# A change to a kernel

A Trainium2 kernel in raw Bass. Each change is traced through the code before it is run; then its result is given, and at the end why.

## The kernel

This version passes the check below. Parts that the changes do not touch are left out, as marked.

~~~python
import numpy as np
import concourse.bass as bass
# ... lines 3 to 8 stand in the diff
AX = mybir.AxisListType.X
P = 128
D = 128
J = 8
# ... lines 13 to 23 stand in the diff
RT = ((6, 17), (6,))
def program(nc, x, src, dst, ea, eps, We, be, W1, b1, bn_g, bn_b, bn_rm, bn_rv, W2, b2, ln_g, ln_b,
            Wm, Wself, out):
    N = x.shape[0]
    E = src.shape[0]
    G = -(-E // GE)
    PAIRS = G // 2
    assert G == 2 * PAIRS and N % (2 * CN) == 0
    DUP = G * GE - E
    CPAIRS = N // (2 * CN)
# ... lines 34 to 40 stand in the diff
        def sb(name, shape, dt=F32):
            return ctx.enter_context(nc.sbuf_tensor(name, shape, dt))
        def ps(name, shape):
            return ctx.enter_context(nc.psum_tensor(name, shape, F32))
        def sem(name):
            return ctx.enter_context(nc.semaphore(name))
        acc = sb("acc", [P, NPAD])
        iota = sb("iota", [P, NPAD])
        ident = sb("ident", [P, P])
# ... lines 50 to 62 left out
        rows = sb("rows", [P, 3, D])
        be_row = sb("be_row", [1, 3, D])
# ... lines 65 to 77 stand in the diff
        vmax = sb("vmax", [P, J])
        vmin = sb("vmin", [P, J])
        viol = sb("viol", [P, 4])
# ... lines 81 to 91 stand in the diff
        psM2 = ps("psM", [P, J, D])
# ... lines 93 to 99 stand in the diff
        s_wT = sem("s_wT")
        s_be = sem("s_be")
# ... lines 102 to 113 left out
        s_hot = sem("s_hot")
        s_seg = sem("s_seg")
        s_acc = sem("s_acc")
        s_chk = sem("s_chk")
        s_chkp = sem("s_chkp")
        s_flag = sem("s_flag")
# ... lines 120 to 126 left out
        g_z = [sem(f"g_z{l}") for l in range(2)]
        g_df = [sem(f"g_df{l}") for l in range(2)]
# ... lines 129 to 141 stand in the diff
        n_h1 = sem("n_h1")
        n_a1 = sem("n_a1")
        n_h2 = [sem(f"n_h2{l}") for l in range(2)]
        n_ch = [sem(f"n_ch{l}") for l in range(2)]
        n_sq = [sem(f"n_sq{l}") for l in range(2)]
        n_aT = sem("n_aT")
# ... lines 148 to 156 stand in the diff
        psN_node = psN[:, 0:TC, 0:NT]
        psM_node = psM2[0:NT, 0:TC, :]
        block = ctx.enter_context(nc.Block())
        def later(value):
            return not isinstance(value, int) or value > 0
        def edges(t, off):
            return t[bass.ds(off, GE)].rearrange("(p j) -> p j", j=J)
        def attrs(off):
            return ea[bass.ds(off, GE), :].rearrange("(p j) d -> p (j d)", j=J)
        def group_offset(i, b, last):
            return E - GE if last and b == 1 else i * (2 * GE) + b * GE
        def node_rows(t, c):
            return t[bass.ds(c * CN, CN), :].rearrange("(t p) d -> p t d", p=NT)
# ... lines 170 to 175 stand in the diff
            sp.dma_start(Ws_sb[:, :], Wself).then_inc(s_const, 16)
            for k, v in enumerate((b1, bn_g, bn_b, bn_rm, bn_rv)):
                sp.dma_start(cols[:, k:k + 1], v.rearrange("(p o) -> p o", o=1)).then_inc(s_const, 16)
            sp.dma_start(cols[:, 5:6], eps.rearrange("(a o) -> a o", o=1).broadcast_to([P, 1])).then_inc(s_const, 16)
            for k, v in enumerate((b2, ln_g, ln_b)):
                sp.dma_start(rows[:, k, :], v.rearrange("(o d) -> o d", o=1).broadcast_to([P, D])).then_inc(s_const, 16)
            sp.dma_start(be_row[:, 0, :], be.rearrange("(o d) -> o d", o=1)).then_inc(s_const, 16)
            sp.wait_ge(s_prep, 5)
            for k in range(3):
                sp.dma_start(be3[k:k + 1, :], be_part[0:1, k, :]).then_inc(s_be, 16)
            def load(i, b, last):
                off = group_offset(i, b, last)
# ... lines 188 to 195 stand in the diff
                    sp.wait_ge(s_tr[b], H * i)
                sp.dma_start(ea_sb[b][:, :, :].rearrange("p j d -> p (j d)"), attrs(off)).then_inc(s_ea[b], 16)
            for b in range(2):
                load(0, b, False)
            with sp.Fori(1, PAIRS - 1) as i:
                for b in range(2):
                    load(i, b, False)
            for b in range(2):
                load(PAIRS - 1, b, True)
            def general_loads(l, sp_off, g):
                if later(g * NW):
                    sp.wait_ge(g_acc[l], g * NW)
                sp.dma_start(srci[0][:, :], edges(src, sp_off)).then_inc(g_in[l], 16)
                sp.dma_start(dsti[0][:, :], edges(dst, sp_off)).then_inc(g_in[l], 16)
# ... lines 210 to 217 stand in the diff
                        general_loads(l, g * GE, g)
                    general_loads(l, E - GE, G - 1)
            general(0)
            def nodes(l, source, target):
                sp.wait_ge(s_done[l], 1)
                def step(i):
                    for b in range(2):
                        c = i * 2 + b
                        if later(16 * i):
                            sp.wait_ge(n_out[l][b], 16 * i)
                        sp.dma_start(xc[b][:, :, :], node_rows(source, c)).then_inc(n_x[l][b], 16)
                    for b in range(2):
                        c = i * 2 + b
                        sp.wait_ge(n_ch[l], c * CH[l] + CH[l])
                        sp.dma_start(node_rows(target, c), oc[b][:, :, :]).then_inc(n_out[l][b], 16)
                step(0)
                with sp.Fori(1, CPAIRS) as i:
                    step(i)
# ... lines 236 to 257 stand in the diff
        def _(pool):
# ... lines 259 to 270 stand in the diff
                for j in range(J):
                    pool.indirect_dma_start(rows_[:, j, :], None, table,
                                            bass.IndirectOffsetOnAxis(ap=idx[:, j:j + 1], axis=0)).then_inc(signal, 16)
            def group(i, b):
                pool.wait_ge(s_ix[b], 16 * i + 16)
                if later(H * i):
                    pool.wait_ge(s_pre[b], H * i)
                gather(x[:, :], srci[b], xg[b], s_xg[b])
            for b in range(2):
                group(0, b)
            with pool.Fori(1, PAIRS) as i:
# ... lines 282 to 289 stand in the diff
                        if later(g * NW):
                            pool.wait_ge(g_acc[l], g * NW)
                        gather(table, srci[0], xg[0], g_xg[l])
                    group(0)
# ... lines 294 to 327 stand in the diff
                for b in range(2):
                    group(i, b)
            act.wait_ge(s_flag, 1)
            v = act.value_load(flag[0:1, 0:1], min_val=0, max_val=1)
            with act.If(v == 1):
                def general_group(g):
                    for h in range(H):
                        act.wait_ge(g_tr, g * H + (h + 1))
# ... lines 336 to 346 left out
            def step(c):
# ... lines 348 to 352 left out
                for k in range(2):
                    act.wait_ge(n_ch[0], c * CH[0] + SQ[0][k])
                    nc.scalar.activation(z[:, 1, :, :], z[:, 0, :, :], ACT.Square).then_inc(n_sq[0], 1)
                    act.wait_ge(n_ch[0], c * CH[0] + RT[0][k])
                    nc.scalar.activation(st[:, 4, :], st[:, 3, :], ACT.Sqrt).then_inc(n_sq[0], 1)
# ... lines 358 to 363 stand in the diff
                    act.wait_ge(n_h2[1], c)
                nc.scalar.copy(aT[:, :, :], psN_node).then_inc(n_aT, 1)
                act.wait_ge(n_ch[1], c * CH[1] + SQ[1][0])
                nc.scalar.activation(z[:, 1, :, :], z[:, 0, :, :], ACT.Square).then_inc(n_sq[1], 1)
                act.wait_ge(n_ch[1], c * CH[1] + RT[1][0])
                nc.scalar.activation(st[:, 4, :], st[:, 3, :], ACT.Sqrt).then_inc(n_sq[1], 1)
            step(0)
            with act.Fori(1, 2 * CPAIRS) as c:
# ... lines 372 to 378 stand in the diff
            n = [0]
            def prep(ins):
                n[0] += 1
                ins.then_inc(s_prep, 1)
# ... lines 383 to 388 left out
            prep(nc.vector.tensor_scalar(one_eps[:, :], cols[:, 5:6], 1.0, None, ALU.add))
            prep(nc.vector.tensor_scalar(bn_t[:, 0:1], cols[:, 4:5], EPS, None, ALU.add))
            dve.wait_ge(s_bn, 1)
            prep(nc.vector.reciprocal(bn_t[:, 2:3], bn_t[:, 1:2]))
            prep(nc.vector.tensor_mul(bn_scale[:, :], bn_t[:, 2:3], cols[:, 1:2]))
# ... lines 394 to 405 stand in the diff
                return dve.value_load(idx[0:1, 0:1], min_val=0, max_val=N - 1)
            def masked(where, signal):
                nc.vector.tensor_mul(relm[:, 0, :], where, keep[:, :]).then_inc(signal, 1)
                dve.wait_ge(signal, 1)
# ... lines 410 to 415 stand in the diff
                base = base_of(dsti[b])
                if later(g):
                    dve.wait_ge(s_hot, g)
                nc.vector.tensor_scalar(rel[:, :], dsti[b][:, :], iota[:, bass.ds(base, 1)], None,
                                        ALU.subtract).then_inc(s_rel, 1)
                dve.wait_ge(s_rel, g * 3 + 1)
# ... lines 422 to 432 stand in the diff
                for h in range(H):
# ... lines 434 to 444 stand in the diff
                for b in range(2):
# ... lines 446 to 451 stand in the diff
                ins.then_inc(s_chk, 1)
                dve.wait_ge(s_chk, k[0])
            chk(nc.vector.tensor_reduce(viol[:, 0:1], vmax[:, :], axis=AX, op=ALU.max))
            chk(nc.vector.tensor_reduce(viol[:, 1:2], vmin[:, :], axis=AX, op=ALU.min))
# ... lines 456 to 462 stand in the diff
                dve.wait_ge(g_in[l], g * (48 - 16 * l) + (48 - 16 * l))
                if later(g * NW):
                    dve.wait_ge(g_acc[l], g * NW)
                nc.vector.tensor_copy(dstf[:, 0, :], dsti[0][:, :]).then_inc(g_df[l], 1)
                dve.wait_ge(g_df[l], g + 1)
                where = masked(dstf[:, 0, :], g_mask[l]) if last else dstf[:, 0, :]
                if l == 0:
                    dve.wait_ge(g_xg[l], g * (16 * J) + 16 * J)
                    if later(g * H):
                        dve.wait_ge(g_msg, g * H)
                    for h in range(H):
                        dve.wait_ge(g_mm, g * H + (h + 1))
                        nc.vector.tensor_add(pre[h][:, :, :], psM[h][:, :, :],
                                             xg[0][:, h * JH:(h + 1) * JH, :]).then_inc(g_pre, 1)
                dve.sem_inc(s_through, 1)
                with dve.Fori(0, NW) as w:
                    nc.vector.tensor_tensor(whot[:, :, :], where.unsqueeze(2).broadcast_to([P, J, WW]),
                                            iota[:, bass.ds(w * WW, WW)].unsqueeze(1).broadcast_to([P, J, WW]),
                                            ALU.is_equal).then_inc(g_hot[l], 1)
                    dve.wait_ge(g_seg[l], g * NW + w + 1)
                    nc.vector.tensor_add(acc[:, bass.ds(w * WW, WW)], acc[:, bass.ds(w * WW, WW)],
# ... lines 484 to 491 stand in the diff
                    general_group(l, 0, False)
                    with dve.Fori(1, G - 1) as g:
                        general_group(l, g, False)
                    general_group(l, G - 1, True)
                    dve.wait_ge(g_acc[l], G * NW)
# ... lines 497 to 502 stand in the diff
                    k[0] += 1
                    ins.then_inc(n_ch[l], 1)
                    dve.wait_ge(n_ch[l], c * CH[l] + k[0])
# ... lines 506 to 509 left out
            def norm(l, c, link, slot, which, result):
                link(nc.vector.tensor_reduce(st[:, 0, :], z[:, slot, :, :], axis=AX, op=ALU.add))
                link(nc.vector.tensor_scalar(st[:, 1, :], st[:, 0, :], 1.0 / D, None, ALU.mult))
                at = link(nc.vector.tensor_sub(z[:, 0, :, :], z[:, slot, :, :], per_row(1)))
# ... lines 514 to 516 left out
                at = link(nc.vector.tensor_scalar(st[:, 3, :], st[:, 2, :], 1.0 / D, EPS, ALU.mult, ALU.add))
# ... lines 518 to 523 left out
            def step(i):
                for b in range(2):
# ... lines 526 to 535 left out
                    if later(c * CH[0]):
                        dve.wait_ge(n_ch[0], c * CH[0])
# ... lines 538 to 542 left out
                    link(nc.vector.scalar_tensor_tensor(out=z[:, 3, :, :], in0=z[:, 2, :, :], scalar=0.0,
# ... lines 544 to 583 stand in the diff
                for b in range(2):
# ... lines 585 to 588 left out
                    nc.vector.tensor_copy(hT[:, :, :], acc[:, bass.ds(c * CN, CN)].rearrange(
                        "d (t n) -> d t n", t=TC)).then_inc(n_hT[1], 1)
                    dve.wait_ge(n_h2[1], c + 1)
                    if later(c * CH[1]):
                        dve.wait_ge(n_ch[1], c * CH[1])
# ... lines 594 to 596 left out
                    norm(1, c, link, 2, 0, oc[b][:, :, :])
            step(0)
            with dve.Fori(1, CPAIRS) as i:
                step(i)
# ... lines 601 to 612 stand in the diff
                        ins = nc.tensor.transpose(psT[h][:, j, :], ea_sb[b][:, h * JH + j, :], ident[:, :])
                    ins.then_inc(signal, 1)
            def project(h, signal):
                nc.tensor.matmul(psM[h][:, :, :], ones3[:, :], be3[:, :].unsqueeze(1).broadcast_to([3, JH, D]),
                                 start=True, stop=False)
                for j in range(JH):
                    ins = nc.tensor.matmul(psM[h][:, j, :], eaT[h][:, j, :], WeT[:, :], start=False,
                                           stop=j == JH - 1)
                ins.then_inc(signal, 1)
            def group(i, b):
                g = i * 2 + b
                pe.wait_ge(s_ea[b], 32 * i + 32)
# ... lines 625 to 635 stand in the diff
                for h in range(H):
                    pe.wait_ge(s_msg, g * 2 + (h + 1))
                    for j in range(JH):
                        ins = nc.tensor.matmul(psA[0][:, 0:W], msg[h][:, j, :], hot[:, h * JH + j, :],
                                               start=h + j == 0, stop=h * JH + j == J - 1)
                ins.then_inc(s_seg, 1)
            for b in range(2):
                group(0, b)
# ... lines 644 to 654 stand in the diff
                            pe.wait_ge(g_in[l], g * 48 + 48)
                            if later(g * H):
                                pe.wait_ge(g_eaT, g * H)
                            transpose_group(0, g_tr)
                            if later(g * H):
                                pe.wait_ge(g_pre, g * H)
                            for h in range(H):
                                pe.wait_ge(g_eaT, g * H + (h + 1))
# ... lines 663 to 667 left out
                        with pe.Fori(0, NW) as w:
                            pe.wait_ge(g_hot[l], g * NW + w + 1)
                            for j in range(J):
                                rows_ = msg[j // JH][:, j % JH, :] if l == 0 else xg[0][:, j, :]
                                ins = nc.tensor.matmul(psA[0][:, :], rows_, whot[:, j, :], start=j == 0,
# ... lines 673 to 678 left out
            def step(i):
                for b in range(2):
# ... lines 681 to 684 left out
                    for t in range(TC):
                        ins = nc.tensor.transpose(psN[:, t, 0:NT], xc[b][:, t, :], ident[0:NT, 0:NT])
# ... lines 687 to 690 left out
                    for t in range(TC):
                        ins = nc.tensor.matmul(psT2[:, t, 0:NT], W1T[:, :], hT[:, t, :], start=True, stop=True)
                    ins.then_inc(n_h1, 1)
                    pe.wait_ge(n_a1, c + 1)
                    if later(c * CH[0]):
                        pe.wait_ge(n_ch[0], c * CH[0])
                    for t in range(TC):
                        ins = nc.tensor.matmul(psM2[0:NT, t, :], aT[:, t, :], W2T[:, :], start=True, stop=True)
                    ins.then_inc(n_h2[0], 1)
# ... lines 700 to 720 stand in the diff
                    c = i * 2 + b
# ... lines 722 to 724 left out
                    for t in range(TC):
                        ins = nc.tensor.transpose(psN[:, t, 0:NT], xc[b][:, t, :], ident[0:NT, 0:NT])
                    ins.then_inc(n_xT[1], 1)
# ... lines 728 to 731 left out
                    for t in range(TC):
                        nc.tensor.matmul(psM2[0:NT, t, :], hT[:, t, :], Wm_sb[:, :], start=True, stop=False)
                        ins = nc.tensor.matmul(psM2[0:NT, t, :], aT[:, t, :], Ws_sb[:, :], start=False, stop=True)
# ... lines 735 to 757 left out
~~~

## The check

Each version is built for the chip and then run in the instruction-level simulator with its race detector on. The run must end, and the outputs must be finite and agree with the reference within bounds. A version can fail by a data race, a semaphore race, a deadlock, NaN or inf, wrong values, a read of memory that it has not written, or a refusal by the build. The simulator fills memory that was never written with NaN and refuses most reads of bytes that still belong to an earlier tile.

## Change 1, to the kernel above

~~~diff
--- before.py
+++ after.py
@@ -3,6 +3,7 @@
 from concourse import mybir
 F32 = mybir.dt.float32
 BF16 = mybir.dt.bfloat16
+F16 = mybir.dt.float16
 I32 = mybir.dt.int32
 ALU = mybir.AluOpType
 ACT = mybir.ActivationFunctionType
@@ -13,11 +14,21 @@
 H = 2
 JH = J // H
 GE = P * J
-W = 64
+W = 40
 WW = 512
 NT = 125
 TC = 5
 CN = NT * TC
+QN = 8
+QT = 4
+QG = 4
+HN = 50
+CB = HN * QN
+GW = QG * QN
+DG = 10
+HP = 10
+NP_ = HN // HP
+ROUND = 12582912.0
 EPS = 1e-5
 CH = (19, 8)
 SQ = ((4, 15), (4,))
@@ -34,7 +45,16 @@
     NW = -(-N // WW)
     NPAD = NW * WW
     assert NPAD >= N + W
+    KT = E // P
+    KREM = E - KT * P
+    KC = -(-(KT + 1) // P)
+    KPAD = KC * P
+    KFULL = KT // P
+    NQ = QG * G
+    DC = 10
+    assert HN * NT == N and DC * CN == N and DC * 2 * DG * GW >= N and NQ * QN >= N and KREM > 0
     x2_dram = nc.dram_tensor("x2_rows", (N, D), F32, kind="Internal").ap()
+    counts = nc.dram_tensor("counts", (G, P, HN * GW), F16, kind="Internal").ap()
     from contextlib import ExitStack
     ctx = ExitStack()
     with ctx:
@@ -65,13 +85,52 @@
         be_part = sb("be_part", [1, 3, D], BF16)
         be3 = sb("be3", [3, D], BF16)
         ones3 = sb("ones3", [3, P], BF16)
-        ea_sb = [sb(f"ea{b}", [P, J, D]) for b in range(2)]
+        reg = sb("reg", [P, 5760])
+        Rh = [reg[:, n * 800:(n + 1) * 800].bitcast(BF16).rearrange("p (t c) -> p t c", t=QT) for n in range(2)]
+        cbuf = [reg[:, 1600 + b * 800:2400 + b * 800].bitcast(F16).rearrange("p (t n) -> p t n", t=HN)
+                for b in range(2)]
+        Lh = [reg[:, 3200 + n * 256:3456 + n * 256].bitcast(BF16).rearrange("p (t c) -> p t c", t=QT)
+              for n in range(2)]
+        ea_sb = [reg[:, 3712 + b * 1024:4736 + b * 1024].rearrange("p (j d) -> p j d", j=J) for b in range(2)]
+        z = reg[0:NT, 0:2560].rearrange("p (s t d) -> p s t d", s=4, t=TC)
+        rest = reg[0:NT, 2560:3840].rearrange("p (s t d) -> p s t d", s=2, t=TC)
+        hT = reg[:, 3840:4465].rearrange("p (t n) -> p t n", t=TC)
+        aT = reg[:, 4480:5105].rearrange("p (t n) -> p t n", t=TC)
         srci = [sb(f"srci{b}", [P, J], I32) for b in range(2)]
         dsti = [sb(f"dsti{b}", [P, J], I32) for b in range(2)]
         xg = [sb(f"xg{b}", [P, J, D]) for b in range(2)]
-        eaT = [sb(f"eaT{h}", [P, JH, P]) for h in range(H)]
-        pre = [sb(f"pre{h}", [P, JH, D]) for h in range(H)]
-        msg = [sb(f"msg{h}", [P, JH, D]) for h in range(H)]
+        mix = sb("mix", [P, 9600])
+        parts = mix[0:NT, :].bitcast(BF16).rearrange("p (s t d) -> p s t d", s=3, t=HN)
+        lo_all = mix[:, 0:KPAD]
+        kk_all = mix[:, KPAD:2 * KPAD]
+        bq_all = mix[:, 2 * KPAD:3 * KPAD]
+        at = 3 * KPAD
+        eaT = [mix[:, at + h * 512:at + h * 512 + 512].rearrange("p (j e) -> p j e", j=JH) for h in range(H)]
+        at += 1024
+        pre = [mix[:, at + h * 512:at + h * 512 + 512].rearrange("p (j e) -> p j e", j=JH) for h in range(H)]
+        at += 1024
+        msg = [mix[:, at + h * 512:at + h * 512 + 512].rearrange("p (j e) -> p j e", j=JH) for h in range(H)]
+        assert at + 1024 <= 9600
+        big = sb("big", [P, 12800])
+        drow = big[:, 0:KPAD]
+        srow = big[:, KPAD:2 * KPAD]
+        drow_i, srow_i = drow.bitcast(I32), srow.bitcast(I32)
+        drow_f = big[:, 2 * KPAD:3 * KPAD]
+        srow_f = big[:, 3 * KPAD:4 * KPAD]
+        iota8 = big[:, 4 * KPAD:4 * KPAD + NQ]
+        below = big[:, 4 * KPAD + NQ:4 * KPAD + NQ + KC * NQ // 2].bitcast(BF16).rearrange("p (c q) -> p c q", c=KC)
+        assert 4 * KPAD + NQ + KC * NQ // 2 <= 12800
+        piece = [big[:, k * 1600:(k + 1) * 1600].bitcast(F16).rearrange("p (g t n) -> p g t n", g=DG, t=HP)
+                 for k in range(NP_)]
+        whot = big[:, 0:J * WW].rearrange("p (j w) -> p j w", j=J)
+        ones_col = sb("ones_col", [P, 1], BF16)
+        starts = sb("starts", [1, NQ], I32)
+        starts_f = sb("starts_f", [1, NQ])
+        tab = sb("tab", [P, CB], F16)
+        tab0 = sb("tab0", [P, P], F16)
+        key = [sb(f"key{n}", [P, 2, QT]) for n in range(2)]
+        found = sb("found", [P, QT])
+        fcol = sb("fcol", [P, 2])
         rel = sb("rel", [P, J])
         relm = sb("relm", [P, 2, J])
         hot = sb("hot", [P, J, W])
@@ -81,11 +140,7 @@
         flag_f = sb("flag_f", [1, 2])
         flag = sb("flag", [1, 1], I32)
         dstf = sb("dstf", [P, 2, J])
-        whot = sb("whot", [P, J, WW])
         xc = [sb(f"xc{b}", [NT, TC, D]) for b in range(2)]
-        hT = sb("hT", [P, TC, NT])
-        aT = sb("aT", [P, TC, NT])
-        z = sb("z", [NT, 4, TC, D])
         st = sb("st", [NT, 12, TC])
         oc = [sb(f"oc{b}", [NT, TC, D]) for b in range(2)]
         psT2 = ps("psT", [P, J, P])
@@ -93,7 +148,10 @@
         psT = [psT2[:, h * JH:(h + 1) * JH, :] for h in range(H)]
         psM = [psM2[:, h * JH:(h + 1) * JH, :] for h in range(H)]
         psA = [ps(f"psA{b}", [P, WW]) for b in range(2)]
-        psN = ps("psN", [P, 8, D])
+        psC2 = ps("psC", [P, 8, D])
+        psN = psC2
+        psC = [psC2[:, 4 * n:4 * n + 4, :].rearrange("p a b -> p (a b)")[:, 0:CB] for n in range(2)]
+        psS = [psM2[0:1, 4 * n:4 * n + 4, :].rearrange("p a b -> p (a b)")[:, 0:NQ // 2] for n in range(2)]
         s_const = sem("s_const")
         s_ioc = sem("s_ioc")
         s_prep = sem("s_prep")
@@ -129,13 +187,26 @@
         g_hot = [sem(f"g_hot{l}") for l in range(2)]
         g_seg = [sem(f"g_seg{l}") for l in range(2)]
         g_acc = [sem(f"g_acc{l}") for l in range(2)]
-        t_ix = [sem(f"t_ix{b}") for b in range(2)]
-        t_xg = [sem(f"t_xg{b}") for b in range(2)]
-        t_ld = sem("t_ld")
-        t_rel = sem("t_rel")
-        t_hot = sem("t_hot")
-        t_seg = [sem(f"t_seg{b}") for b in range(2)]
-        t_acc = sem("t_acc")
+        e_clr = sem("e_clr")
+        e_row = sem("e_row")
+        e_f = sem("e_f")
+        e_tr = sem("e_tr")
+        e_cp = sem("e_cp")
+        e_nm = sem("e_nm")
+        e_bl = sem("e_bl")
+        e_cnt = sem("e_cnt")
+        e_st = sem("e_st")
+        c_key = sem("c_key")
+        c_hot = sem("c_hot")
+        c_mm = sem("c_mm")
+        c_ev = sem("c_ev")
+        c_st = [sem(f"c_st{b}") for b in range(2)]
+        p_sp = sem("p_sp")
+        p_ld = [sem(f"p_ld{k}") for k in range(NP_)]
+        p_us = sem("p_us")
+        p_ev = sem("p_ev")
+        flag2 = sb("flag2", [1, 1], I32)
+        s_flag2 = sem("s_flag2")
         n_x = [[sem(f"n_x{l}{b}") for b in range(2)] for l in range(2)]
         n_xT = [sem(f"n_xT{l}") for l in range(2)]
         n_hT = [sem(f"n_hT{l}") for l in range(2)]
@@ -148,9 +219,7 @@
         n_out = [[sem(f"n_out{l}{b}") for b in range(2)] for l in range(2)]
         s_through = sem("s_through")
         s_acc0 = sem("s_acc0")
-        t_acc0 = sem("t_acc0")
         s_mask = sem("s_mask")
-        t_mask = sem("t_mask")
         g_mask = [sem(f"g_mask{l}") for l in range(2)]
         s_done = [sem(f"s_done{l}") for l in range(2)]
         psT_node = psT2[:, 0:TC, 0:NT]
@@ -170,6 +239,15 @@
         SMALL = 3 + 2 + 6 + 3 + 1
         @block.sync
         def _(sp):
+            sp.wait_ge(e_clr, 2)
+            cut = KFULL * P * P
+            for rows_i, t in ((drow_i, dst), (srow_i, src)):
+                sp.dma_start(rows_i[:, 0:KFULL * P].rearrange("p (c e) -> p c e", c=KFULL),
+                             t[0:cut].rearrange("(c p e) -> p c e", p=P, e=P)).then_inc(e_row, 16)
+                sp.dma_start(rows_i[0:KT - KFULL * P, KFULL * P:KPAD],
+                             t[cut:KT * P].rearrange("(p e) -> p e", e=P)).then_inc(e_row, 16)
+                sp.dma_start(rows_i[KT - KFULL * P:KT - KFULL * P + 1, KFULL * P:KFULL * P + KREM],
+                             t[KT * P:E].rearrange("(o e) -> o e", o=1)).then_inc(e_row, 16)
             for k, w in enumerate((We, W1, W2)):
                 sp.dma_start(wrow[:, k, :], w).then_inc(s_const, 16)
             sp.dma_start(Wm_sb[:, :], Wm).then_inc(s_const, 16)
@@ -188,8 +266,8 @@
                 if later(16 * J * i):
                     sp.wait_ge(s_xg[b], 16 * J * i)
                 sp.sem_inc(s_through, 1)
-                if later(2 * i):
-                    sp.wait_ge(s_acc, 2 * i)
+                if later(2 * i + b - 1):
+                    sp.wait_ge(s_acc, 2 * i + b - 1)
                 sp.dma_start(srci[b][:, :], edges(src, off)).then_inc(s_ix[b], 16)
                 sp.dma_start(dsti[b][:, :], edges(dst, off)).then_inc(s_ea[b], 16)
                 if later(H * i):
@@ -210,8 +288,8 @@
                 if l == 0:
                     sp.dma_start(ea_sb[0][:, :, :].rearrange("p j d -> p (j d)"), attrs(sp_off)).then_inc(g_in[l], 16)
             def general(l):
-                sp.wait_ge(s_flag, 1)
-                v = sp.value_load(flag[0:1, 0:1], min_val=0, max_val=1)
+                sp.wait_ge((s_flag, s_flag2)[l], 1)
+                v = sp.value_load((flag, flag2)[l][0:1, 0:1], min_val=0, max_val=1)
                 with sp.If(v == 1):
                     general_loads(l, 0, 0)
                     with sp.Fori(1, G - 1) as g:
@@ -236,22 +314,20 @@
                 for b in range(2):
                     sp.wait_ge(n_out[l][b], 16 * CPAIRS)
             nodes(0, x, x2_dram)
-            def load2(i, b, last):
-                off = group_offset(i, b, last)
-                if later(16 * J * i):
-                    sp.wait_ge(t_xg[b], 16 * J * i)
-                sp.sem_inc(s_through, 1)
-                if later(2 * i):
-                    sp.wait_ge(t_acc, 2 * i)
-                sp.dma_start(srci[b][:, :], edges(src, off)).then_inc(t_ix[b], 16)
-                sp.dma_start(dsti[b][:, :], edges(dst, off)).then_inc(t_ix[b], 16)
             for b in range(2):
-                load2(0, b, False)
-            with sp.Fori(1, PAIRS - 1) as i:
-                for b in range(2):
-                    load2(i, b, False)
-            for b in range(2):
-                load2(PAIRS - 1, b, True)
+                sp.wait_ge(c_st[b], 16 * PAIRS)
+            def dense_loads(c):
+                for h in range(2):
+                    for k in range(NP_):
+                        if later(c * (2 * NP_) + (h * NP_ + k - NP_ + 1)):
+                            sp.wait_ge(p_us, c * (2 * NP_) + (h * NP_ + k - NP_ + 1))
+                        sp.dma_start(piece[k][:, :, :, :],
+                                     counts[bass.ds(c * (2 * DG) + h * DG, DG), :, k * HP * GW:(k + 1) * HP * GW]
+                                     .rearrange("g p (t n) -> p g t n", t=HP)).then_inc(p_ld[k], 16)
+            dense_loads(0)
+            with sp.Fori(1, DC) as c:
+                dense_loads(c)
+            sp.wait_ge(p_ev, 2 * DC)
             general(1)
             nodes(1, x2_dram, out)
         @block.gpsimd
@@ -259,12 +335,19 @@
             pool.memset(ident[:, :], 0.0).then_inc(s_ioc, 1)
             pool.memset(keep[:, :], 1.0).then_inc(s_ioc, 1)
             pool.memset(ones3[:, :], 1.0).then_inc(s_ioc, 1)
-            pool.wait_ge(s_ioc, 3)
+            pool.memset(ones_col[:, :], 1.0).then_inc(s_ioc, 1)
+            pool.wait_ge(s_ioc, 4)
             pool.affine_select(out=ident[:, :], in_=ident[:, :], compare_op=ALU.not_equal, fill=1.0, base=0,
                                pattern=[[-1, P]], channel_multiplier=1).then_inc(s_ioc, 1)
             pool.affine_select(out=keep[:, :], in_=keep[:, :], compare_op=ALU.is_ge, fill=0.0, base=-DUP,
                                pattern=[[1, J]], channel_multiplier=J).then_inc(s_ioc, 1)
             pool.iota(iota[:, :], [[1, NPAD]], base=0, channel_multiplier=0,
+                      allow_small_or_imprecise_dtypes=True).then_inc(s_ioc, 1)
+            pool.iota(iota8, [[QN, NQ]], base=0, channel_multiplier=0,
+                      allow_small_or_imprecise_dtypes=True).then_inc(s_ioc, 1)
+            pool.iota(tab[:, :], [[1, CB]], base=1, channel_multiplier=0,
+                      allow_small_or_imprecise_dtypes=True).then_inc(s_ioc, 1)
+            pool.iota(tab0[:, :], [[1, P]], base=0, channel_multiplier=0,
                       allow_small_or_imprecise_dtypes=True).then_inc(s_ioc, 1)
             def gather(table, idx, rows_, signal):
                 pool.sem_inc(s_through, 1)
@@ -282,8 +365,8 @@
                 for b in range(2):
                     group(i, b)
             def general(l, table):
-                pool.wait_ge(s_flag, 1)
-                v = pool.value_load(flag[0:1, 0:1], min_val=0, max_val=1)
+                pool.wait_ge((s_flag, s_flag2)[l], 1)
+                v = pool.value_load((flag, flag2)[l][0:1, 0:1], min_val=0, max_val=1)
                 with pool.If(v == 1):
                     def group(g):
                         pool.wait_ge(g_in[l], g * (48 - 16 * l) + (48 - 16 * l))
@@ -294,34 +377,57 @@
                     with pool.Fori(1, G) as g:
                         group(g)
             general(0, x[:, :])
+            def split(i):
+                for b in range(2):
+                    c = i * 2 + b
+                    pool.wait_ge(n_ch[0], c * CH[0] + CH[0])
+                    part = [parts[:, k, bass.ds(c * TC, TC), :] for k in range(3)]
+                    pool.tensor_copy(part[0], oc[b][:, :, :]).then_inc(p_sp, 1)
+                    pool.wait_ge(p_sp, c * 5 + 1)
+                    pool.tensor_sub(rest[:, 0, :, :], oc[b][:, :, :], part[0]).then_inc(p_sp, 1)
+                    pool.wait_ge(p_sp, c * 5 + 2)
+                    pool.tensor_copy(part[1], rest[:, 0, :, :]).then_inc(p_sp, 1)
+                    pool.wait_ge(p_sp, c * 5 + 3)
+                    pool.tensor_sub(rest[:, 1, :, :], rest[:, 0, :, :], part[1]).then_inc(p_sp, 1)
+                    pool.wait_ge(p_sp, c * 5 + 4)
+                    pool.tensor_copy(part[2], rest[:, 1, :, :]).then_inc(p_sp, 1)
+            split(0)
+            with pool.Fori(1, CPAIRS) as i:
+                split(i)
             for b in range(2):
                 pool.wait_ge(n_out[0][b], 16 * CPAIRS)
-            def group2(i, b):
-                pool.wait_ge(t_ix[b], 32 * i + 32)
-                if later(i):
-                    pool.wait_ge(t_seg[b], i)
-                gather(x2_dram[:, :], srci[b], xg[b], t_xg[b])
-            for b in range(2):
-                group2(0, b)
-            with pool.Fori(1, PAIRS) as i:
-                for b in range(2):
-                    group2(i, b)
             general(1, x2_dram[:, :])
         @block.scalar
         def _(act):
+            for n_, (out_, ps_) in enumerate(((srow[:, 0:J * P], psT2[:, :, :]),
+                                              (srow[:, J * P:KPAD], psC2[:, 0:KC - J, :]),
+                                              (drow[:, 0:J * P], psM2[:, :, :]),
+                                              (drow[:, J * P:KPAD], psT2[:, 0:KC - J, :]))):
+                act.wait_ge(e_tr, n_ + 1)
+                nc.scalar.copy(out_.rearrange("p (c e) -> p c e", e=P), ps_).then_inc(e_cp, 1)
             act.wait_ge(s_prep, 7)
             nc.scalar.activation(bn_t[:, 1:2], bn_t[:, 0:1], ACT.Sqrt).then_inc(s_bn, 1)
             def group(i, b):
+                g = i * 2 + b
                 for h in range(H):
                     act.wait_ge(s_tr[b], H * i + h + 1)
                     if later(4 * i + 2 * b):
                         act.wait_ge(s_mm, 4 * i + 2 * b)
                     nc.scalar.copy(eaT[h][:, :, :], psT[h][:, :, :]).then_inc(s_eaT, 1)
+                if later(16 * i):
+                    act.wait_ge(c_st[b], 16 * i)
+                for q in range(QG):
+                    act.wait_ge(c_mm, g * QG + (q + 1))
+                    nc.scalar.copy(cbuf[b][:, :, q * QN:(q + 1) * QN],
+                                   psC[q % 2].rearrange("p (t n) -> p t n", t=HN)).then_inc(c_ev, 1)
                 for h in range(H):
                     act.wait_ge(s_pre[b], H * i + h + 1)
                     if later(2 * i + b):
                         act.wait_ge(s_seg, 2 * i + b)
                     nc.scalar.activation(msg[h][:, :, :], pre[h][:, :, :], ACT.Relu).then_inc(s_msg, 1)
+                act.wait_ge(c_ev, g * QG + QG)
+                act.dma_start(counts[bass.ds(g, 1), :, :].rearrange("g p f -> (g p) f"),
+                              cbuf[b][:, :, :].rearrange("p t n -> p (t n)")).then_inc(c_st[b], 16)
             for b in range(2):
                 group(0, b)
             with act.Fori(1, PAIRS) as i:
@@ -358,6 +464,14 @@
             step(0)
             with act.Fori(1, 2 * CPAIRS) as c:
                 step(c)
+            def dense(c):
+                for h in range(2):
+                    act.wait_ge(p_us, c * (2 * NP_) + NP_ * (h + 1))
+                    nc.scalar.copy(acc[:, bass.ds(c * (2 * DG * GW) + h * DG * GW, DG * GW)],
+                                   psA[h][:, 0:DG * GW]).then_inc(p_ev, 1)
+            dense(0)
+            with act.Fori(1, DC) as c:
+                dense(c)
             def step(c):
                 act.wait_ge(n_xT[1], c + 1)
                 if later(c):
@@ -372,7 +486,10 @@
                 step(c)
         @block.vector
         def _(dve):
+            nc.vector.memset(drow_i, -1).then_inc(e_clr, 1)
+            nc.vector.memset(srow_i, -1).then_inc(e_clr, 1)
             nc.vector.memset(acc[:, :], 0.0).then_inc(s_acc0, 1)
+            nc.vector.memset(found[:, :], 0.0).then_inc(s_acc0, 1)
             nc.vector.memset(vmax[:, :], 0.0).then_inc(s_acc0, 1)
             nc.vector.memset(vmin[:, :], 0.0).then_inc(s_acc0, 1)
             dve.wait_ge(s_const, 16 * SMALL)
@@ -394,12 +511,69 @@
             prep(nc.vector.tensor_sub(bn_t[:, 3:4], cols[:, 0:1], cols[:, 3:4]))
             prep(nc.vector.scalar_tensor_tensor(out=bn_bias[:, :], in0=bn_t[:, 3:4], scalar=bn_scale[:, :],
                                                 in1=cols[:, 2:3], op0=ALU.mult, op1=ALU.add))
-            dve.wait_ge(s_ioc, 6)
+            dve.wait_ge(s_ioc, 10)
             prep(nc.vector.tensor_scalar(keep1[:, :], keep[:, :], -1.0, None, ALU.add))
             dve.wait_ge(s_wT, 1)
             for k, t in enumerate((WeT, W1T, W2T)):
                 nc.vector.tensor_copy(t[:, :], psT[0][:, k, :]).then_inc(s_ready, 1)
-            dve.wait_ge(s_acc0, 3)
+            dve.wait_ge(s_acc0, 4)
+            dve.wait_ge(e_row, 96)
+            nc.vector.tensor_copy(srow_f, srow_i).then_inc(e_f, 1)
+            nc.vector.tensor_copy(drow_f, drow_i).then_inc(e_f, 1)
+            dve.wait_ge(e_f, 2)
+            dve.wait_ge(s_ioc, 10)
+            for c in range(KC):
+                nc.vector.tensor_scalar(below[:, c, :], iota8, drow_f[:, c * P:c * P + 1], None,
+                                        ALU.is_gt).then_inc(e_bl, 1)
+            m = [0]
+            def number(ins):
+                m[0] += 1
+                ins.then_inc(e_nm, 1)
+                dve.wait_ge(e_nm, m[0])
+            dve.wait_ge(e_cp, 2)
+            number(nc.vector.tensor_scalar(lo_all, srow, 1.0 / NT, 0.5 / NT - 0.5, ALU.mult, ALU.add))
+            number(nc.vector.tensor_scalar(kk_all, lo_all, ROUND, None, ALU.add))
+            number(nc.vector.tensor_scalar(kk_all, kk_all, -ROUND, None, ALU.add))
+            number(nc.vector.scalar_tensor_tensor(out=lo_all, in0=kk_all, scalar=-float(NT), in1=srow,
+                                                  op0=ALU.mult, op1=ALU.add))
+            dve.wait_ge(e_cp, 4)
+            number(nc.vector.tensor_scalar(srow, drow, 1.0 / QN, 0.5 / QN - 0.5, ALU.mult, ALU.add))
+            number(nc.vector.tensor_scalar(srow, srow, ROUND, None, ALU.add))
+            number(nc.vector.tensor_scalar(bq_all, srow, -ROUND, None, ALU.add))
+            number(nc.vector.scalar_tensor_tensor(out=drow, in0=bq_all, scalar=-float(QN), in1=drow,
+                                                  op0=ALU.mult, op1=ALU.add))
+            number(nc.vector.scalar_tensor_tensor(out=kk_all, in0=kk_all, scalar=float(QN), in1=drow,
+                                                  op0=ALU.mult, op1=ALU.add))
+            number(nc.vector.tensor_scalar(kk_all, kk_all, 1.0, None, ALU.add))
+            dve.wait_ge(e_cnt, 1)
+            for n_ in range(2):
+                nc.vector.tensor_scalar(starts_f[:, n_ * (NQ // 2):(n_ + 1) * (NQ // 2)], psS[n_],
+                                        -float(KPAD - KT), 0.0, ALU.add, ALU.max).then_inc(e_st, 1)
+            dve.wait_ge(e_st, 2)
+            nc.vector.tensor_scalar(starts[:, :], starts_f[:, :], float(KT + 1 - QT), None,
+                                    ALU.min).then_inc(e_st, 1)
+            dve.wait_ge(e_st, 3)
+            def block(g, q):
+                n_ = q % 2
+                dve.sem_inc(s_through, 1)
+                first = dve.value_load(starts[0:1, bass.ds(g * QG + q, 1)], min_val=0, max_val=KT + 1 - QT)
+                if later(g * QG + (q - 1)):
+                    dve.wait_ge(c_mm, g * QG + (q - 1))
+                    dve.wait_ge(c_hot, g * QG + (q - 1))
+                nc.vector.tensor_copy(key[n_][:, 0, :], lo_all[:, bass.ds(first, QT)]).then_inc(c_key, 1)
+                nc.vector.scalar_tensor_tensor(out=key[n_][:, 1, :], in0=bq_all[:, bass.ds(first, QT)],
+                                               scalar=iota[:, bass.ds(g * QG + q, 1)],
+                                               in1=kk_all[:, bass.ds(first, QT)],
+                                               op0=ALU.is_equal, op1=ALU.mult).then_inc(c_key, 1)
+                dve.wait_ge(c_key, g * (3 * QG) + (3 * q + 2))
+                nc.vector.scalar_tensor_tensor(out=found[:, :], in0=key[n_][:, 1, :], scalar=1.0, in1=found[:, :],
+                                               op0=ALU.min, op1=ALU.add).then_inc(c_key, 1)
+                for t in range(QT):
+                    nc.vector.tensor_scalar(Lh[n_][:, t, :], tab0[:, :], key[n_][:, 0, t:t + 1], None, ALU.is_equal)
+                    ins = nc.vector.tensor_scalar(Rh[n_][:, t, :], tab[:, :], key[n_][:, 1, t:t + 1], None,
+                                                  ALU.is_equal)
+                ins.then_inc(c_hot, 1)
+                dve.wait_ge(c_key, g * (3 * QG) + (3 * q + 3))
             hot_in1 = iota[:, 0:W].unsqueeze(1).broadcast_to([P, J, W])
             def base_of(idx):
                 dve.sem_inc(s_through, 1)
@@ -410,6 +584,13 @@
                 nc.vector.tensor_add(relm[:, 1, :], relm[:, 0, :], keep1[:, :]).then_inc(signal, 1)
                 dve.wait_ge(signal, 2)
                 return relm[:, 1, :]
+            def add(g, b):
+                base = base_of(dsti[b])
+                dve.wait_ge(s_seg, g + 1)
+                if later(g):
+                    dve.wait_ge(s_acc, g)
+                nc.vector.tensor_add(acc[:, bass.ds(base, W)], acc[:, bass.ds(base, W)],
+                                     psA[0][:, 0:W]).then_inc(s_acc, 1)
             def group(i, b, last):
                 g = i * 2 + b
                 dve.wait_ge(s_ea[b], 32 * i + 32)
@@ -422,11 +603,14 @@
                 nc.vector.tensor_tensor(vmax[:, :], vmax[:, :], rel[:, :], ALU.max).then_inc(s_rel, 1)
                 nc.vector.tensor_tensor(vmin[:, :], vmin[:, :], rel[:, :], ALU.min).then_inc(s_rel, 1)
                 dve.wait_ge(s_rel, g * 3 + 3)
-                where = masked(rel[:, :], s_mask) if last and b == 1 else rel[:, :]
-                if later(g):
-                    dve.wait_ge(s_seg, g)
-                nc.vector.tensor_tensor(hot[:, :, :], where.unsqueeze(2).broadcast_to([P, J, W]), hot_in1,
-                                        ALU.is_equal).then_inc(s_hot, 1)
+                for q in range(QG):
+                    block(g, q)
+                    if q == 1:
+                        if later(g):
+                            add(g - 1, 1 - b)
+                        where = masked(rel[:, :], s_mask) if last and b == 1 else rel[:, :]
+                        nc.vector.tensor_tensor(hot[:, :, :], where.unsqueeze(2).broadcast_to([P, J, W]), hot_in1,
+                                                ALU.is_equal).then_inc(s_hot, 1)
                 dve.wait_ge(s_xg[b], 16 * J * i + 16 * J)
                 if later(2 * g):
                     dve.wait_ge(s_msg, 2 * g)
@@ -434,11 +618,6 @@
                     dve.wait_ge(s_mm, g * 2 + (h + 1))
                     nc.vector.tensor_add(pre[h][:, :, :], psM[h][:, :, :],
                                          xg[b][:, h * JH:(h + 1) * JH, :]).then_inc(s_pre[b], 1)
-                dve.wait_ge(s_seg, g + 1)
-                if later(g):
-                    dve.wait_ge(s_acc, g)
-                nc.vector.tensor_add(acc[:, bass.ds(base, W)], acc[:, bass.ds(base, W)],
-                                     psA[0][:, 0:W]).then_inc(s_acc, 1)
             for b in range(2):
                 group(0, b, False)
             with dve.Fori(1, PAIRS - 1) as i:
@@ -446,6 +625,7 @@
                     group(i, b, False)
             for b in range(2):
                 group(PAIRS - 1, b, True)
+            add(G - 1, 1)
             k = [0]
             def chk(ins):
                 k[0] += 1
@@ -456,7 +636,10 @@
             chk(nc.vector.tensor_scalar(viol[:, 2:3], viol[:, 0:1], float(-(W - 1)), None, ALU.add))
             chk(nc.vector.tensor_scalar(viol[:, 3:4], viol[:, 1:2], -1.0, None, ALU.mult))
             chk(nc.vector.tensor_max(viol[:, 0:1], viol[:, 2:3], viol[:, 3:4]))
+            chk(nc.vector.tensor_reduce(fcol[:, 0:1], found[:, :], axis=AX, op=ALU.add))
             dve.wait_ge(s_chkp, 1)
+            chk(nc.vector.tensor_reduce(flag_f[:, 1:2], psA[1][0:1, P:2 * P], axis=AX, op=ALU.add))
+            nc.vector.tensor_scalar(flag2[:, :], flag_f[:, 1:2], float(E), None, ALU.not_equal).then_inc(s_flag2, 1)
             chk(nc.vector.tensor_reduce(flag_f[:, 0:1], psA[1][0:1, 0:P], axis=AX, op=ALU.max))
             nc.vector.tensor_scalar(flag[:, :], flag_f[:, 0:1], 0.0, None, ALU.is_gt).then_inc(s_flag, 1)
             def general_group(l, g, last):
@@ -484,8 +667,8 @@
                                          psA[0][:, :]).then_inc(g_acc[l], 1)
                     dve.wait_ge(g_acc[l], g * NW + w + 1)
             def general(l):
-                dve.wait_ge(s_flag, 1)
-                v = dve.value_load(flag[0:1, 0:1], min_val=0, max_val=1)
+                dve.wait_ge((s_flag, s_flag2)[l], 1)
+                v = dve.value_load((flag, flag2)[l][0:1, 0:1], min_val=0, max_val=1)
                 with dve.If(v == 1):
                     nc.vector.memset(acc[:, :], 0.0).then_inc(g_z[l], 1)
                     dve.wait_ge(g_z[l], 1)
@@ -497,6 +680,8 @@
             dve.wait_ge(s_acc, G)
             general(0)
             nc.vector.memset(st[:, 11, :], 0.0).then_inc(s_done[0], 1)
+            for b in range(2):
+                dve.wait_ge(c_st[b], 16 * PAIRS)
             def chain(l, c):
                 k = [0]
                 def link(ins):
@@ -544,40 +729,12 @@
                                                         in1=xc[b][:, :, :], op0=ALU.max, op1=ALU.add))
                     if later(16 * i):
                         dve.wait_ge(n_out[0][b], 16 * i)
+                        dve.wait_ge(p_sp, c * 5 - 5)
                     norm(0, c, link, 3, 1, oc[b][:, :, :])
             step(0)
             with dve.Fori(1, CPAIRS) as i:
                 step(i)
-            nc.vector.memset(acc[:, :], 0.0).then_inc(t_acc0, 1)
-            dve.wait_ge(t_acc0, 1)
-            def group2(i, b, last):
-                g = i * 2 + b
-                dve.wait_ge(t_ix[b], 32 * i + 32)
-                base = base_of(dsti[b])
-                if later(g):
-                    dve.wait_ge(t_hot, g)
-                nc.vector.tensor_scalar(rel[:, :], dsti[b][:, :], iota[:, bass.ds(base, 1)], None,
-                                        ALU.subtract).then_inc(t_rel, 1)
-                dve.wait_ge(t_rel, g + 1)
-                where = masked(rel[:, :], t_mask) if last and b == 1 else rel[:, :]
-                for bb, n_ in ((0, i + 1 if b else i), (1, i)):
-                    if later(n_):
-                        dve.wait_ge(t_seg[bb], n_)
-                nc.vector.tensor_tensor(hot[:, :, :], where.unsqueeze(2).broadcast_to([P, J, W]), hot_in1,
-                                        ALU.is_equal).then_inc(t_hot, 1)
-                dve.wait_ge(t_seg[b], i + 1)
-                if later(g):
-                    dve.wait_ge(t_acc, g)
-                nc.vector.tensor_add(acc[:, bass.ds(base, W)], acc[:, bass.ds(base, W)],
-                                     psA[0][:, 0:W]).then_inc(t_acc, 1)
-            for b in range(2):
-                group2(0, b, False)
-            with dve.Fori(1, PAIRS - 1) as i:
-                for b in range(2):
-                    group2(i, b, False)
-            for b in range(2):
-                group2(PAIRS - 1, b, True)
-            dve.wait_ge(t_acc, G)
+            dve.wait_ge(p_ev, 2 * DC)
             general(1)
             nc.vector.memset(st[:, 11, :], 0.0).then_inc(s_done[1], 1)
             def step(i):
@@ -601,12 +758,37 @@
         @block.tensor
         def _(pe):
             pe.wait_ge(s_const, 16 * SMALL)
-            pe.wait_ge(s_ioc, 6)
+            pe.wait_ge(s_ioc, 10)
             for k in range(3):
                 last_ = nc.tensor.transpose(psT[0][:, k, :], wrow[:, k, :], ident[:, :])
             last_.then_inc(s_wT, 1)
             pe.wait_ge(s_ready, 3)
+            pe.wait_ge(e_f, 2)
+            for n_, (in_, c0, out_) in enumerate(((srow_f, 0, psT2), (srow_f, J, psC2),
+                                                  (drow_f, 0, psM2), (drow_f, J, psT2))):
+                if n_ == 3:
+                    pe.wait_ge(e_cp, 1)
+                for c in range(c0, min(c0 + J, KC)):
+                    ins = nc.tensor.transpose(out_[:, c - c0, :], in_[:, c * P:(c + 1) * P], ident[:, :])
+                ins.then_inc(e_tr, 1)
+            pe.wait_ge(e_cp, 3)
+            pe.wait_ge(e_bl, KC)
+            for c in range(KC):
+                for n_ in range(2):
+                    ins = nc.tensor.matmul(psS[n_], ones_col[:, :], below[:, c, n_ * (NQ // 2):(n_ + 1) * (NQ // 2)],
+                                           start=c == 0, stop=c == KC - 1)
+            ins.then_inc(e_cnt, 1)
+            pe.wait_ge(e_cp, 4)
+            pe.wait_ge(e_st, 2)
             pe.wait_ge(s_be, 48)
+            def block(g, q):
+                pe.wait_ge(c_hot, g * QG + (q + 1))
+                if later(g * QG + (q - 1)):
+                    pe.wait_ge(c_ev, g * QG + (q - 1))
+                for t in range(QT):
+                    ins = nc.tensor.matmul(psC[q % 2], Lh[q % 2][:, t, :], Rh[q % 2][:, t, :], start=t == 0,
+                                           stop=t == QT - 1)
+                ins.then_inc(c_mm, 1)
             def transpose_group(b, signal):
                 for h in range(H):
                     for j in range(JH):
@@ -625,11 +807,14 @@
                 if later(2 * g):
                     pe.wait_ge(s_eaT, 2 * g)
                 transpose_group(b, s_tr[b])
+                block(g, 0)
                 if later(H * (i + b)):
                     pe.wait_ge(s_pre[1 - b], H * (i + b))
                 for h in range(H):
                     pe.wait_ge(s_eaT, g * 2 + (h + 1))
                     project(h, s_mm)
+                for q in range(1, QG):
+                    block(g, q)
                 pe.wait_ge(s_hot, g + 1)
                 if later(g):
                     pe.wait_ge(s_acc, g)
@@ -644,11 +829,12 @@
             with pe.Fori(1, PAIRS) as i:
                 for b in range(2):
                     group(i, b)
-            pe.wait_ge(s_chk, 5)
+            pe.wait_ge(s_chk, 6)
+            nc.tensor.matmul(psA[1][0:1, P:2 * P], fcol[:, 0:1], ident[:, :], start=True, stop=True)
             nc.tensor.matmul(psA[1][0:1, 0:P], viol[:, 0:1], ident[:, :], start=True, stop=True).then_inc(s_chkp, 1)
             def general(l):
-                pe.wait_ge(s_flag, 1)
-                v = pe.value_load(flag[0:1, 0:1], min_val=0, max_val=1)
+                pe.wait_ge((s_flag, s_flag2)[l], 1)
+                v = pe.value_load((flag, flag2)[l][0:1, 0:1], min_val=0, max_val=1)
                 with pe.If(v == 1):
                     def group(g):
                         if l == 0:
@@ -700,21 +886,23 @@
             step(0)
             with pe.Fori(1, CPAIRS) as i:
                 step(i)
-            def group2(i, b):
-                g = i * 2 + b
-                pe.wait_ge(t_hot, g + 1)
-                pe.wait_ge(t_xg[b], 16 * J * i + 16 * J)
-                if later(g):
-                    pe.wait_ge(t_acc, g)
-                for j in range(J):
-                    ins = nc.tensor.matmul(psA[0][:, 0:W], xg[b][:, j, :], hot[:, j, :], start=j == 0,
-                                           stop=j == J - 1)
-                ins.then_inc(t_seg[b], 1)
-            for b in range(2):
-                group2(0, b)
-            with pe.Fori(1, PAIRS) as i:
-                for b in range(2):
-                    group2(i, b)
+            def dense(c):
+                for h in range(2):
+                    if later(c * 2 + (h - 1)):
+                        pe.wait_ge(p_ev, c * 2 + (h - 1))
+                    for k in range(NP_):
+                        pe.wait_ge(p_ld[k], c * 32 + 16 * (h + 1))
+                        for t in range(HP):
+                            for part in range(3):
+                                ins = nc.tensor.matmul(
+                                    psA[h][:, 0:DG * GW].rearrange("p (g n) -> p g n", g=DG),
+                                    parts[:, part, k * HP + t, :], piece[k][0:NT, :, t, :],
+                                    start=k + t + part == 0, stop=k * HP + t == HN - 1 and part == 2)
+                        ins.then_inc(p_us, 1)
+            pe.wait_ge(p_sp, 5 * DC)
+            dense(0)
+            with pe.Fori(1, DC) as c:
+                dense(c)
             general(1)
             def step(i):
                 for b in range(2):
~~~

### Trace

1. The diff, hunk by hunk.
   - Constants: `W` becomes 40, and `QN`, `QT`, `QG`, `HN`, `DG`, `HP`, `DC` and an F16 type are added, with the DRAM tensor `counts`.
   - Buffers: `reg`, `mix` and `big` are carved into aliases (`Rh`, `cbuf`, `Lh`, `ea_sb`, `z`, `rest`, `hT`, `aT`, `parts`, `lo_all`, `eaT`, `pre`, `msg`, `drow`, `srow`, `below`, `piece`, `whot`).
   - PSUM: `psN` becomes `psC2`, and `psS` is a view of `psM2`.
   - Semaphores: the `t_*` ones go; `e_*`, `c_*`, `p_*` and `s_flag2` arrive.
   - sync: row loads of `dst` and `src` first, the `s_acc` wait shifted, `load2` replaced by `dense_loads`.
   - gpsimd: more iotas (`s_ioc` to 10), `split` in place of `group2`.
   - scalar: four copies out of PSUM placed first, evacuation of `psC`, a store to `counts`, `dense`.
   - vector: two memsets, row numbering, `block`, `add` delayed by a group, a second flag, `group2` removed.
   - tensor: transposes of the rows, counting matmuls, `block`, `dense`.

2. Space. `reg`, `mix` and `big` take 23040 + 38400 + 51200 = 112640 bytes per partition. With N = 50·125 = 6250, `NPAD` is 6656, so `acc` and `iota` take 53248 and `xg` 8192, about 174 KB in all. `xc` and `oc` add 10240. The total with the omitted names cannot be formed. PSUM has `psT`, `psM` and `psC` at two banks each and `psA` two: eight banks.

3. `s_ioc` count. Four memsets, two `affine_select`, then `iota`, `iota8`, `tab` and `tab0` give 10, which is what vector and tensor wait for.

4. Row loads. sync waits `e_clr` 2; vector issues `nc.vector.memset(drow_i, -1)` and the `srow_i` one before any wait, so this opens. Six DMAs each add 16 to `e_row`, giving the 96 that vector awaits. sync then issues the constants, which do not depend on the rows.

5. Does the start of the scalar queue fit the start of the others? Scalar's first instruction is now `act.wait_ge(e_tr, n_ + 1)` with `n_` = 0, so `e_tr >= 1`. Three more waits, up to `e_tr >= 4`, follow before `act.wait_ge(s_prep, 7)` and `nc.scalar.activation(bn_t[:, 1:2], bn_t[:, 0:1], ACT.Sqrt).then_inc(s_bn, 1)`. The only printed increment of `s_bn` is that Sqrt.

6. Who raises `e_tr`? Only tensor, with `ins.then_inc(e_tr, 1)` after a run of row transposes. Before the first of them stand `pe.wait_ge(s_const, 16 * SMALL)`, `pe.wait_ge(s_ioc, 10)`, `pe.wait_ge(s_ready, 3)` and `pe.wait_ge(e_f, 2)`. So `e_tr` = 1 needs `s_ready` = 3 and `e_f` = 2.

7. Who raises those? Both come from vector. `s_ready` is raised by the copies `nc.vector.tensor_copy(t[:, :], psT[0][:, k, :]).then_inc(s_ready, 1)`, and `e_f` by `nc.vector.tensor_copy(srow_f, srow_i)` and its `drow_f` twin. In vector's program the order is: memsets, `dve.wait_ge(s_const, 16 * SMALL)`, the first preps, `dve.wait_ge(s_bn, 1)`, the reciprocal, further preps, `dve.wait_ge(s_ioc, 10)`, `dve.wait_ge(s_wT, 1)`, the `s_ready` copies, `dve.wait_ge(e_row, 96)`, the `e_f` copies. The `s_bn` wait precedes both signals.

8. Does a way round exist? Values at the stall: `e_tr` 0, `s_bn` 0, `s_ready` 0, `e_f` 0. Scalar waits for tensor (`e_tr` 1), tensor waits for vector (`s_ready` 3, then `e_f` 2), vector waits for scalar (`s_bn` 1). Each engine has its own instruction stream, and the Trainium skill gives the scalar and vector queues as strict FIFO, so the Sqrt cannot overtake the first wait and the `e_f` copies cannot overtake `s_bn`. Tensor's reorder concerns only weight loads, not these waits. The omitted vector lines 383 to 388 lie before the quoted preps and do not remove the printed `s_bn` wait; the omitted semaphore lines are only declarations. Before the change the scalar program began with `act.wait_ge(s_prep, 7)`, which vector and the others could reach, so the ring is new.

9. Is an earlier failure possible? sync also stops, at `sp.wait_ge(s_prep, 5)` or soon after, without a fault. Data touched before the stall: `drow_i` and `srow_i` written by memset then by DMA, ordered by `e_clr`; `psT[0]` written by the weight transposes only, and not read, since vector never passes `s_bn`. Pool fills its tables and then gathers after `s_ix`, reading `x`, which is an input. No race shows there.

10. Remaining places, briefly. `load` waits `s_acc >= 2i + b - 1`, matching the delayed `add` of group 2i + b - 2, the previous user of `dsti[b]`. `hot` is rewritten after `add(g - 1)` has waited `s_seg >= g`. `psC` is guarded by `c_ev >= idx - 1`, and `Lh`/`Rh` by `c_mm >= idx - 1`. `piece[k]` load number idx waits `p_us >= idx - 4`, and its previous use is number idx - 5. `oc[b]` waits `p_sp >= 5c - 5`, which covers the split of chunk c - 2.

11. One open bound: `dense_loads` reads groups up to 9·20 + 10 + 10 = 200 of `counts`, whose first size is G. The asserts give only 32·G >= 6250, so G >= 196; E is not printed. That access would come long after the stall.

12. Forecast. The three-engine ring of steps 5 to 8 holds on every schedule and is met in the prologue, before any output is written. The possible bound of step 11 ranks below it, unless the build itself refuses that slice. The run should stop with scalar, tensor and vector waiting on one another.

Verdict before the run: it deadlocks (chance of passing: 3 in 100).

### Result

The version deadlocked.

~~~text
DeadlockException: Deadlock detected!
simulate(): machine quiescent with 21 timeline(s) still parked — deadlock:
  core 0 I-1158: parked on SemWait { wait: SyncWait { sync_type: semaphore, id: 105, ant_name: Some("s_bn"), wait_mode: sem_ge_imm, wait_value: Some(1), wait_reg: None }, receive_overhead_ns: 7 }
  core 0 I-3398: parked on SemWait { wait: SyncWait { sync_type: semaphore, id: 106, ant_name: Some("s_ready"), wait_mode: sem_ge_imm, wait_value: Some(3), wait_reg: None }, receive_overhead_ns: 12 }
  core 0 I-4796: parked on SemWait { wait: SyncWait { sync_type: semaphore, id: 124, ant_name: Some("s_acc"), wait_mode: sem_ge_reg, wait_value: None, wait_reg: Some("SP_tmp_97") }, receive_overhead_ns: 0 }
  core 0 I-507: parked on SemWait { wait: SyncWait { sync_type: semaphore, id: 109, ant_name: Some("s_ix0"), wait_mode: sem_ge_reg, wait_value: None, wait_reg: Some("Pool_tmp_503") }, receive_overhead_ns: 8 }
  core 0 I-842: parked on SemWait { wait: SyncWait { sync_type: semaphore, id: 150, ant_name: Some("e_tr"), wait_mode: sem_ge_imm, wait_value: Some(1), wait_reg: None }, receive_overhead_ns: 8 }
[cut]
~~~

## Trying a fix

Steps 5 to 8 found this ring. In the message, I-1158 is parked on `s_bn` 1, I-3398 on `s_ready` 3 and I-842 on `e_tr` 1; the list is cut. The BN Sqrt has to precede the scalar queue's `e_tr` waits.

~~~diff
--- before.py
+++ after.py
@@ -400,4 +400,6 @@
         @block.scalar
         def _(act):
+            act.wait_ge(s_prep, 7)
+            nc.scalar.activation(bn_t[:, 1:2], bn_t[:, 0:1], ACT.Sqrt).then_inc(s_bn, 1)
             for n_, (out_, ps_) in enumerate(((srow[:, 0:J * P], psT2[:, :, :]),
                                               (srow[:, J * P:KPAD], psC2[:, 0:KC - J, :]),
@@ -406,6 +408,4 @@
                 act.wait_ge(e_tr, n_ + 1)
                 nc.scalar.copy(out_.rearrange("p (c e) -> p c e", e=P), ps_).then_inc(e_cp, 1)
-            act.wait_ge(s_prep, 7)
-            nc.scalar.activation(bn_t[:, 1:2], bn_t[:, 0:1], ACT.Sqrt).then_inc(s_bn, 1)
             def group(i, b):
                 g = i * 2 + b
~~~

The Sqrt then waits only for `s_prep` 7, as it did before the change. Vector passes `s_bn`, raises `s_ready` and `e_f`, tensor raises `e_tr`, and the four copies follow. No count and no buffer moves. The printed waits of `block`, `add` and `dense` trace without a new ring. The main risk is a fault the stall hid. Chance of passing: 62 in 100.

The patched version passed the check.

The pass confirms that putting the Sqrt ahead of the four copies opens the start and that no later wait that the run reached, `dense` included, hid a second failure; the patched version was not run on a chip. It cures the fault and keeps the whole change. It adds no order that was not there, because `e_tr` 1 already needs vector to have passed `s_bn`. The pass does not print G.

## Why change 1 failed

The deciding rule is program order: each queue meets its waits as the code writes them, and a ring of such waits never opens. The Trainium skill's PSUM page calls the ScalarE and VectorE queues strict FIFO, so a chip should hang too (inferred, not run). Before change 1 the Sqrt stood first on scalar, behind `s_prep` 7 alone.

The trace in hindsight. Steps 5 to 8 decided it.

Step 1 names two new memsets on vector; the diff adds three, the third on `found`. Step 9 left open where sync stops. The message places it past `sp.wait_ge(s_prep, 5)`, which opens. Sync loads both buffers for trip 0 and parks in trip 1, b = 0, at `s_acc` ≥ 2·1 + 0 − 1 = 1, after `s_xg[0]` reached 128; the message names `s_acc` with a register value.

Step 8 touched left-out vector lines; the message, with vector parked on `s_bn`, confirms that they do not matter. Step 11's bound (200 against G ≥ 196) is not a shown fault: the patched version keeps that slice and passed, though G is still not printed.

To carry over. When a change puts a new wait anywhere in one engine's queue, check whether a signal that now stands behind it is needed, directly or through other engines, by whatever must open that wait.
